# Per-tap folded depthwise weights: full-height zero-padded stationary operands in the expert scratch, with the scratch clear moved behind them

A Trainium2 kernel in raw Bass, reviewed for correctness before it was run.

## The reference

~~~python
import numpy as np
import jax
import jax.numpy as jnp
def _softmax(x, axis=-1):
    return jax.nn.softmax(x, axis=axis)
def _gelu(x):
    return jax.nn.gelu(x, approximate=True)
def _silu(x):
    return jax.nn.silu(x)
def _sigmoid(x):
    return jax.nn.sigmoid(x)
def _layernorm(x, axis=-1, eps=1e-05):
    m = jnp.mean(x, axis=axis, keepdims=True)
    v = jnp.var(x, axis=axis, keepdims=True)
    return (x - m) / jnp.sqrt(v + eps)
def _scatter_add(tgt, idx, src, axis=0):
    return tgt.at[idx].add(src)
def _segment_sum(src, seg, n):
    return jax.ops.segment_sum(src, seg, n)
kernel_name = 'mk_adaln_d1_jaxref_r8_268de6'
def setup_inputs(seed: int=0):
    np.random.seed(seed)
    _w = jnp.asarray
    def _L0_attn_setup():
        import jax, jax.numpy as jnp
        import numpy as np
        B, L, D = (4, 512, 128)
        DS, EXP, DC = (16, 2, 4)
        DI = EXP * D
        K_SYM = max(3, 2 * DC + 1)
        def _linear(x, w, b):
            return jnp.einsum('blc,oc->blo', x, w) + b
        def _dwconv(x, kernel, bias, pad_l, pad_r):
            y = jax.lax.conv_general_dilated(x.transpose(0, 2, 1), kernel, window_strides=(1,), padding=[(pad_l, pad_r)], dimension_numbers=('NCH', 'OIH', 'NCH'), feature_group_count=x.shape[-1])
            return y.transpose(0, 2, 1) + bias
        def _rmsnorm(x, w, eps=1e-06):
            scale = jax.lax.rsqrt(jnp.mean(x * x, axis=-1, keepdims=True) + eps)
            return w * x * scale
        key = jax.random.key(seed)
        ks = jax.random.split(key, 12)
        def n(k, shape, s=0.02):
            return jax.random.normal(k, shape, jnp.float32) * s
        return {'x': jax.random.normal(ks[0], (B, L, D), jnp.float32), 'norm_w': jnp.ones((D,), jnp.float32), 'in_w': n(ks[1], (2 * DI, D)), 'in_b': jnp.zeros((2 * DI,), jnp.float32), 'dwa_k': n(ks[2], (DI, 1, DC)), 'dwa_b': jnp.zeros((DI,), jnp.float32), 'A': n(ks[3], (DI, DS)), 'Bm': n(ks[4], (DS, DI)), 'sym_k': n(ks[5], (DI, 1, K_SYM)), 'sym_b': jnp.zeros((DI,), jnp.float32), 'pw_w': n(ks[6], (DI, DI)), 'pw_b': jnp.zeros((DI,), jnp.float32), 'ha_w': n(ks[7], (DI // 2, DI)), 'ha_b': jnp.zeros((DI // 2,), jnp.float32), 'hb_w': n(ks[8], (DI // 2, DI)), 'hb_b': jnp.zeros((DI // 2,), jnp.float32), 'fuse_w': n(ks[9], (DI, DI)), 'fuse_b': jnp.zeros((DI,), jnp.float32), 'out_w': n(ks[10], (D, DI)), 'out_b': jnp.zeros((D,), jnp.float32)}
    _L0_attn_in = _L0_attn_setup()
    def _L0_ffn_setup():
        import jax, jax.numpy as jnp
        import numpy as np
        NUM_EXPERTS = 160
        TOP_K = 8
        ROUTED_SCALE = 2.5
        HIDDEN = 128
        INTER = 64
        key = jax.random.key(seed)
        ks = jax.random.split(key, 7)
        B, S = (1, 256)
        return {'hidden_states': jax.random.normal(ks[0], (B, S, HIDDEN), dtype=jnp.float32), 'router_w': jax.random.normal(ks[1], (NUM_EXPERTS, HIDDEN), dtype=jnp.float32) * 0.02, 'expert_bias': jnp.zeros((NUM_EXPERTS,), dtype=jnp.float32), 'w_gate': jax.random.normal(ks[2], (NUM_EXPERTS, INTER, HIDDEN), dtype=jnp.float32) * 0.02, 'w_down': jax.random.normal(ks[3], (NUM_EXPERTS, HIDDEN, INTER), dtype=jnp.float32) * 0.02, 'w_gate_shared': jax.random.normal(ks[4], (INTER, HIDDEN), dtype=jnp.float32) * 0.02, 'w_down_shared': jax.random.normal(ks[5], (HIDDEN, INTER), dtype=jnp.float32) * 0.02}
    _L0_ffn_in = _L0_ffn_setup()
    _L0_c = _w((lambda *s: np.random.randn(*s).astype(np.float32) * 0.05)(4, 128))
    _L0_wmod = _w((lambda *s: np.random.randn(*s).astype(np.float32) * 0.05)(128, 6 * 128) * 128 ** (-0.5))
    _d = {'L0_attn_x': _L0_attn_in['x'], 'L0_attn_norm_w': _L0_attn_in['norm_w'], 'L0_attn_in_w': _L0_attn_in['in_w'], 'L0_attn_in_b': _L0_attn_in['in_b'], 'L0_attn_dwa_k': _L0_attn_in['dwa_k'], 'L0_attn_dwa_b': _L0_attn_in['dwa_b'], 'L0_attn_A': _L0_attn_in['A'], 'L0_attn_Bm': _L0_attn_in['Bm'], 'L0_attn_sym_k': _L0_attn_in['sym_k'], 'L0_attn_sym_b': _L0_attn_in['sym_b'], 'L0_attn_pw_w': _L0_attn_in['pw_w'], 'L0_attn_pw_b': _L0_attn_in['pw_b'], 'L0_attn_ha_w': _L0_attn_in['ha_w'], 'L0_attn_ha_b': _L0_attn_in['ha_b'], 'L0_attn_hb_w': _L0_attn_in['hb_w'], 'L0_attn_hb_b': _L0_attn_in['hb_b'], 'L0_attn_fuse_w': _L0_attn_in['fuse_w'], 'L0_attn_fuse_b': _L0_attn_in['fuse_b'], 'L0_attn_out_w': _L0_attn_in['out_w'], 'L0_attn_out_b': _L0_attn_in['out_b'], 'L0_ffn_router_w': _L0_ffn_in['router_w'], 'L0_ffn_expert_bias': _L0_ffn_in['expert_bias'], 'L0_ffn_w_gate': _L0_ffn_in['w_gate'], 'L0_ffn_w_down': _L0_ffn_in['w_down'], 'L0_ffn_w_gate_shared': _L0_ffn_in['w_gate_shared'], 'L0_ffn_w_down_shared': _L0_ffn_in['w_down_shared'], 'L0_c': _L0_c, 'L0_wmod': _L0_wmod}
    _x0 = _d['L0_attn_x']
    _d['L0_attn_x'] = jax.random.normal(jax.random.fold_in(jax.random.key(seed), 1), (4, 512, 128), dtype=_x0.dtype)
    del _x0
    return _d
def reference(L0_attn_x, L0_attn_norm_w, L0_attn_in_w, L0_attn_in_b, L0_attn_dwa_k, L0_attn_dwa_b, L0_attn_A, L0_attn_Bm, L0_attn_sym_k, L0_attn_sym_b, L0_attn_pw_w, L0_attn_pw_b, L0_attn_ha_w, L0_attn_ha_b, L0_attn_hb_w, L0_attn_hb_b, L0_attn_fuse_w, L0_attn_fuse_b, L0_attn_out_w, L0_attn_out_b, L0_ffn_router_w, L0_ffn_expert_bias, L0_ffn_w_gate, L0_ffn_w_down, L0_ffn_w_gate_shared, L0_ffn_w_down_shared, L0_c, L0_wmod):
    def _L0_attn_ref(x, norm_w, in_w, in_b, dwa_k, dwa_b, A, Bm, sym_k, sym_b, pw_w, pw_b, ha_w, ha_b, hb_w, hb_b, fuse_w, fuse_b, out_w, out_b):
        import jax, jax.numpy as jnp
        import numpy as np
        B, L, D = (4, 512, 128)
        DS, EXP, DC = (16, 2, 4)
        DI = EXP * D
        K_SYM = max(3, 2 * DC + 1)
        def _linear(x, w, b):
            return jnp.einsum('blc,oc->blo', x, w) + b
        def _dwconv(x, kernel, bias, pad_l, pad_r):
            y = jax.lax.conv_general_dilated(x.transpose(0, 2, 1), kernel, window_strides=(1,), padding=[(pad_l, pad_r)], dimension_numbers=('NCH', 'OIH', 'NCH'), feature_group_count=x.shape[-1])
            return y.transpose(0, 2, 1) + bias
        def _rmsnorm(x, w, eps=1e-06):
            scale = jax.lax.rsqrt(jnp.mean(x * x, axis=-1, keepdims=True) + eps)
            return w * x * scale
        residual = x
        h = _rmsnorm(x, norm_w)
        h = _linear(h, in_w, in_b)
        gate, val = (h[..., :DI], h[..., DI:])
        gate = jax.nn.sigmoid(gate)
        a = _dwconv(val, dwa_k, dwa_b, 1, 2)
        a = jnp.einsum('bld,ds->bls', a, A)
        a = jnp.einsum('bls,sd->bld', a, Bm)
        b = _dwconv(val, sym_k, sym_b, K_SYM // 2, K_SYM // 2)
        b = jax.nn.silu(b)
        b = _linear(b, pw_w, pw_b)
        a = _linear(a, ha_w, ha_b)
        b = _linear(b, hb_w, hb_b)
        y = jnp.concatenate([a, b], axis=-1)
        y = _linear(y, fuse_w, fuse_b)
        y = gate * y
        y = _linear(y, out_w, out_b)
        return residual + y
    def _L0_ffn_ref(hidden_states, router_w, expert_bias, w_gate, w_down, w_gate_shared, w_down_shared):
        import jax, jax.numpy as jnp
        import numpy as np
        NUM_EXPERTS = 160
        TOP_K = 8
        ROUTED_SCALE = 2.5
        HIDDEN = 128
        INTER = 64
        B, S, H = hidden_states.shape
        x = hidden_states.reshape(-1, H)
        T = x.shape[0]
        logits = x @ router_w.T + expert_bias[None, :]
        probs = jax.nn.sigmoid(logits)
        top_w, top_idx = jax.lax.top_k(probs, TOP_K)
        top_w = top_w / (jnp.sum(top_w, axis=-1, keepdims=True) + 1e-09)
        top_w = top_w * ROUTED_SCALE
        combine = jnp.zeros((T, NUM_EXPERTS), dtype=x.dtype)
        combine = combine.at[jnp.arange(T)[:, None], top_idx].set(top_w)
        h1 = jax.nn.silu(jnp.einsum('th,eih->eti', x, w_gate))
        h1w = h1 * combine.T[:, :, None]
        routed = jnp.einsum('eti,ehi->th', h1w, w_down)
        shared = jax.nn.silu(x @ w_gate_shared.T) @ w_down_shared.T
        return (routed + shared).reshape(B, S, H)
    x = L0_attn_x
    mod = (_silu(L0_c) @ L0_wmod).reshape(L0_c.shape[0], 6, 1, -1)
    sa, ca, ga, sb, cb, gb = (mod[:, 0], mod[:, 1], mod[:, 2], mod[:, 3], mod[:, 4], mod[:, 5])
    ga = (2 * (ga >= 0) - 1) * jnp.maximum(jnp.abs(ga), 0.25)
    gb = (2 * (gb >= 0) - 1) * jnp.maximum(jnp.abs(gb), 0.25)
    h = _layernorm(x, axis=-1) * (1 + ca) + sa
    x = x + ga * _L0_attn_ref(h, L0_attn_norm_w, L0_attn_in_w, L0_attn_in_b, L0_attn_dwa_k, L0_attn_dwa_b, L0_attn_A, L0_attn_Bm, L0_attn_sym_k, L0_attn_sym_b, L0_attn_pw_w, L0_attn_pw_b, L0_attn_ha_w, L0_attn_ha_b, L0_attn_hb_w, L0_attn_hb_b, L0_attn_fuse_w, L0_attn_fuse_b, L0_attn_out_w, L0_attn_out_b)
    h = _layernorm(x, axis=-1) * (1 + cb) + sb
    x = x + gb * _L0_ffn_ref(h, L0_ffn_router_w, L0_ffn_expert_bias, L0_ffn_w_gate, L0_ffn_w_down, L0_ffn_w_gate_shared, L0_ffn_w_down_shared)
    return x
_drawn_inputs = setup_inputs
def setup_inputs(seed=0):
    import zlib
    import numpy as np
    out = dict(_drawn_inputs(seed))
    spreads = {'L0_attn_norm_w': (1.0, 0.6),
     'L0_attn_in_b': (0.0, 0.8),
     'L0_attn_dwa_b': (0.0, 0.8),
     'L0_attn_sym_b': (0.0, 0.8),
     'L0_attn_pw_b': (0.0, 0.8),
     'L0_attn_ha_b': (0.0, 0.8),
     'L0_attn_hb_b': (0.0, 0.8),
     'L0_attn_fuse_b': (0.0, 0.8),
     'L0_attn_out_b': (0.0, 1.67),
     'L0_ffn_expert_bias': (0.0, 0.8)}
    factors = {'L0_attn_in_w': 8.0,
     'L0_attn_dwa_k': 8.0,
     'L0_attn_A': 8.0,
     'L0_attn_Bm': 8.0,
     'L0_attn_sym_k': 8.0,
     'L0_attn_pw_w': 8.0,
     'L0_attn_ha_w': 8.0,
     'L0_attn_hb_w': 8.0,
     'L0_attn_fuse_w': 8.0,
     'L0_attn_out_w': 8.0,
     'L0_ffn_router_w': 8.0,
     'L0_ffn_w_gate': 8.0,
     'L0_ffn_w_down': 8.0,
     'L0_ffn_w_gate_shared': 8.0,
     'L0_ffn_w_down_shared': 8.0}
    for name, (base, spread) in spreads.items():
        noise = np.random.default_rng([zlib.crc32(name.encode()), seed]).standard_normal(out[name].shape)
        drawn = base * np.exp(spread * noise) if base else spread * noise
        out[name] = jnp.asarray(drawn.astype(out[name].dtype))
    for name, factor in factors.items():
        out[name] = (out[name] * factor).astype(out[name].dtype)
    return out
~~~

## The kernel before

This version failed with a data race:

~~~text
PsumBankConflict: PSUM bank conflict (core 0): PE WRITE(bank4) and the earlier PE WRITE(bank4) both use PSUM bank 4, partitions 0-31, and nothing orders them: the earlier instruction is PE instruction #88 and engine PE is only synchronized with PE instructions through #25. PSUM collision: two Tensor Engine matmuls from different row tiles (stationary operands at SBUF partitions 0 and 32, tiling mode 32x128) write the same PSUM bank quadrant (partitions 0-127 and 0-127) without ordering. The PE array runs different row tiles of one tiling mode concurrently; on trn2 this is NRT error 1004 (PSUM_COLLISION) at 4 or more fp32 columns per matmul and silently wrong sums at 1-2 columns. Order the two with a semaphore wait, or put them on different banks. (neuron-cc's scheduler fences such pairs, in a pass concourse does not run; Tile serializes the accesses to each PSUM bank.)
Prior Instruction I-8120 :  PE Matmult wait:S[fold3_sb]>=1 out=[dt.float32@bank4_set:[[512, 128], [1, 256]]] in=[dt.float32@pool_d_set+512:[[3072, 32], [1, 256]], dt.float32@pool_d_set+384:[[3072, 32], [1, 128]]] start_tensor_calc=True stop_tensor_calc=True tile_size=(32, 128) tile_position=(0, 0) 
Current Instruction I-8121 :  PE Matmult out=[dt.float32@bank4_set+256:[[512, 128], [1, 256]]] in=[dt.float32@pool_d_set+98816:[[3072, 32], [1, 256]], dt.float32@pool_d_set+98688:[[3072, 32], [1, 128]]] start_tensor_calc=True stop_tensor_calc=True tile_size=(32, 128) tile_position=(32, 0)  update:S[wk_ps]++1
~~~

Parts that the change does not touch are left out, as marked.

~~~python
from contextlib import ExitStack
import concourse.bass as bass
from concourse import mybir
F32 = mybir.dt.float32
F16 = mybir.dt.float16
I32 = mybir.dt.int32
U32 = mybir.dt.uint32
ALU = mybir.AluOpType
ACT = mybir.ActivationFunctionType
AX = mybir.AxisListType
P = 128
B, L, D = 4, 512, 128
DI = 2 * D
ML = DI // P
DS, DC = 16, 4
KS = 9
PADL = KS // 2
NT = L // P
E, TOPK, INTER = 160, 8, 64
ROUTED_SCALE = 2.5
PAIRS = E // 2
WS = 16.0
ES = 64.0
PARTS = 2
CPP = B // PARTS
TPP = CPP * NT
CAP = CPP * L
T0 = 64
XROWS = E * CAP
GP = 4
STATIC = PAIRS // GP
OTILES = 128
OG = 8
OVER = OTILES // OG
STEPS = STATIC + OVER
YROWS = XROWS + OTILES * T0
XRING = 4
GRING = 2
PIECE = 8
NPIECE = 2 * PAIRS // PIECE
STAGING = 2
ON_POOL = 8
ZCOLS = 2048
NEWTON = 12
MAGIC = float(3 * 2 ** 22)
BITS = 1597463007.0
V = {}
_at = 0
for _n, _w in (("norm_w", 1), ("in_b", 4), ("dwa_b", ML), ("sym_b", ML), ("pw_b", ML),
               ("ha_b", 1), ("hb_b", 1), ("dwa_k", ML * DC), ("sym_k", ML * KS), ("A", ML * DS), ("BmT", ML * DS),
               ("cT", B), ("jcol", 1), ("phalf", 1), ("iota", E)):
    V[_n] = (_at, _w)
    _at += _w
NV = _at
M = {}
# ... lines 56 to 60 left out
NM = _at
C = {}
# ... lines 63 to 66 left out
NCST = _at
# ... lines 68 to 120 left out
def build(nc, x, vecs, mats, wmod_d, outT_d, consts, rows, frow_d, symT, sdT, idf_c, wg, wd, out):
    xs = [nc.dram_tensor(f"xs{h}", (XROWS, 2 * D), F16, kind="Internal").ap() for h in range(PARTS)]
    ys = [nc.dram_tensor(f"ys{h}", (YROWS, D), F32, kind="Internal").ap() for h in range(PARTS)]
    with ExitStack() as ctx:
        def sb(name, shape, dt=F32):
            return ctx.enter_context(nc.sbuf_tensor(name, shape, dt))
        def sem(name):
            return ctx.enter_context(nc.semaphore(name))
        bank = [ctx.enter_context(nc.psum_tensor(f"bank{i}", [P, 512], F32)) for i in range(8)]
        A0, A1, A2, A3, TB, UB, Y0, Y1 = bank
        A0h, TBh = A0[:].bitcast(F16), TB[:].bitcast(F16)
        wg_h, wg_l = sb("wg_h", [P, PAIRS * P], F16), sb("wg_l", [P, PAIRS * P], F16)
        wd_h, wd_l = sb("wd_h", [P, PAIRS * P], F16), sb("wd_l", [P, PAIRS * P], F16)
# ... lines 134 to 138 left out
        wc_h, wc_l = sb("wc_h", [P, KS * DI], F16), sb("wc_l", [P, KS * DI], F16)
        wa_h, wa_l = sb("wa_h", [P, DC * DI], F16), sb("wa_l", [P, DC * DI], F16)
        wb_h, wb_l = sb("wb_h", [P, ML, DI], F16), sb("wb_l", [P, ML, DI], F16)
        wof = sb("wof", [P, ML, D])
# ... lines 143 to 190 left out
        tab = [sb(f"tab{i}", [1, 3, OTILES], I32) for i in range(PARTS)]
        xg = [pool_a[:, 512 * i:512 * (i + 1)].bitcast(F16).rearrange("p (q d) -> p q d", q=GP) for i in range(XRING)]
        xT = [pool_a[:, 2048 + 512 * i:2560 + 512 * i].bitcast(F16).rearrange("p (a s) -> p a s", a=2)
              for i in range(2)]
        mat = pool_a
        pool_b = sb("pool_b", [P, 2048])
        ysb = [pool_b[:, 1024 * i:1024 * (i + 1)].rearrange("p (q d) -> p q d", d=D) for i in range(2)]
        zero, wmod = pool_b[:, 0:ZCOLS // 2].bitcast(F16), pool_b[:, 1024:1024 + 6 * D]
        frow = pool_b[0:1, 1024 + 6 * D:2048]
        pool_c = sb("pool_c", [P, 2048])
        stage_sb = [pool_c[:, 1024 * i:1024 * (i + 1)] for i in range(STAGING)]
        yg = [pool_c[:, 1024 * i:1024 * (i + 1)].rearrange("p (k d) -> p k d", k=TOPK) for i in range(GRING)]
        zo, ot = sb("zo", [P, D]), [sb(f"ot{i}", [P, D]) for i in range(2)]
        pool_d = sb("pool_d", [P, 3072])
        g32 = [pool_d[:, 512 * i:512 * (i + 1)] for i in range(2)]
        go_h = [pool_d[:, 1024 + 256 * i:1280 + 256 * i].bitcast(F16) for i in range(2)]
        go_l = [pool_d[:, 1536 + 256 * i:1792 + 256 * i].bitcast(F16) for i in range(2)]
        bd_all = pool_d[:, 2048:3072].bitcast(F16)
        bd_h = [bd_all[:, 512 * i:512 * (i + 1)].rearrange("p (q s) -> p q s", q=GP) for i in range(2)]
        bd_l = [bd_all[:, 1024 + 512 * i:1536 + 512 * i].rearrange("p (q s) -> p q s", q=GP) for i in range(2)]
        gmat, qmat = pool_d[:, 0:P], pool_d[:, P:P + DI]
        wzT, waf = pool_d[:, 384:512], pool_d[:, 512:768]
        ak, a1, bm4 = (pool_d[:, 768 + i * DI:768 + (i + 1) * DI].rearrange("p (m k) -> p m k", m=ML) for i in range(3))
        bzc, byc, jbc = (pool_d[:, 1536 + 64 * i:1600 + 64 * i] for i in range(3))
        scol = pool_d[:, 1728:1856].rearrange("p (m k) -> p m k", m=ML)
        one64, jb = pool_d[0:1, 1856:1920], pool_d[:, 1920:1921]
        def v(name, i=0, n=1):
            at = V[name][0] + i
            return vec[:, at:at + n]
        def m(name, i=0, n=None):
            at, w = M[name]
            return mat[:, at + i:at + (w if n is None else i + n)]
        def k(name, rows=P):
            at, w = C[name]
            return cst[0:rows, at:at + w]
        ebias, outb = brow[:, 0:E], brow[:, E:E + D]
        s = {n: sem(n) for n in (
            "ld_vec ld_wmod ld_mat ld_outT ld_cst ld_rows ld_frow ld_sym ld_sd ld_idf x_in0 x_in1 zeroed0 zeroed1 "
            "zset pads one_set silu_c scb_set mod_ps mod_half mod_set wof_set wo_hi wo_lo gout_set rout_hi rout_set "
            "ak_set fold1 fold1_sb jb_set fold2 fold2_sb fold3 fold3_sb cols_set wk_ps wa_hi wa_lo rows_ps rows_hi rows_lo "
            "wb_ps wb_hi wb_lo scol_set sc_ps sc_hi sc_lo nws_set winf_set win_hi win_lo sym_set wc_hi wc_lo "
            "small_hi small_lo rr_hi rr_lo piece_sc piece_hi lo_pool lo_dve "
            "stats aggr t1_set newton h_set sq_set u_set base_set hr_hi hr_lo hnT_ps hnT_set conv_ps s_hi s_lo gate_ps gate_set "
            "y_ps gy_set g_hi g_lo o_ps x2_set stats2 aggr2 t2_set h2_set hl_hi hl_lo h2T_ps h2T_set lg_ps pr_set sh_ps sh_hi sh_lo "
            "mx_set rp_set mask_set rk_ps key_set kx_set idx_set cnt_set wk_set sm_set sme_set rs_set wt_set sd_ps t3_set res_set "
            "tbl tbl_ps tbl_ps2 tab_set sel_set one_e "
            "tr_ps xT_set up_ps s32_set gm_set gh_set lo_set dn_ps y_set st_y0 st_y1 scat0 scat1 scat2 scat3 "
            "gath0 gath1 yw comb_read z_set ot_set out_st0 out_st1"
        ).split()}
        ld_piece = [sem(f"ld_piece{i}") for i in range(STAGING)]
        ld_x = [sem(f"ld_x{i}") for i in range(XRING)]
        wpiece = [wg[:, i * 1024:(i + 1) * 1024] for i in range(NPIECE // 2)] + \
                 [wd[:, i * 1024:(i + 1) * 1024] for i in range(NPIECE // 2)]
        xv = x.rearrange("b (n p) d -> b p n d", p=P)
        ov = out.rearrange("b (n p) d -> (b n) p d", p=P)
        def bc(ap, n):
            return ap.rearrange("p (t o) -> p t o", o=1).broadcast_to([P, ap.shape[1], n])
        def modr(c, j, n=NT):
            return mod[:, c:c + 1, j * D:(j + 1) * D].broadcast_to([P, n, D])
        def row(c, j):
# ... lines 251 to 261 left out
        def _(sp):
# ... lines 263 to 287 left out
            for i in range(STAGING):
                load_piece(i)
            sp.wait_ge(s["zset"], 1)
            clear(0)
            for i in range(STAGING, 8):
# ... lines 293 to 346 left out
                    for n in range(3):
                        load(h_, n)
                if i == STATIC - 3:
                    sp.wait_ge(s["tab_set"], h_ + 1)
                if i + 3 < STEPS:
                    load(h_, i + 3)
                if i >= 2:
                    store(h_, i - 2)
            def comb(h_, t):
                n = h_ * TPP + t
                sp.wait_ge(s["ot_set"], n + 1)
                sp.dma_start(ov[n], ot[n % 2][:]).then_inc(s[f"out_st{n % 2}"], 16)
            walk(nothing, nothing, nothing, nothing, step, comb)
            for i in range(2):
                sp.wait_ge(s[f"out_st{i}"], 16 * PARTS * TPP // 2)
        @block.gpsimd
        def _(pool):
            g = nc.gpsimd
            g.memset(pool_d[:, 768:1921], 0.0).then_inc(s["pads"], 1)
            g.memset(zero, 0.0).then_inc(s["zset"], 1)
            g.memset(hnT[:], 0.0).then_inc(s["pads"], 1)
            g.memset(bd_all, 0.0).then_inc(s["pads"], 1)
            g.memset(ones_e[:], 1.0).then_inc(s["one_e"], 1)
            pool.wait_ge(s["pads"], 1)
            for i in (4, 36):
                g.memset(one64[:, i:i + 1], 1.0).then_inc(s["one_set"], 1)
            def piece(a, b):
                for i in range(a, min(b, ON_POOL)):
                    at = slice(i % (NPIECE // 2) * 1024, (i % (NPIECE // 2) + 1) * 1024)
                    hi, lo = (wg_h, wg_l) if i < NPIECE // 2 else (wd_h, wd_l)
                    pool.wait_ge(s["piece_hi"], i + 1)
                    g.tensor_tensor(lo[:, at], stage_sb[i % STAGING], hi[:, at], ALU.subtract).then_inc(s["lo_pool"], 1)
            def att(c, n):
                if n == 11:
                    h_ = c // CPP
                    if c % CPP == 0:
                        pool.wait_ge(s[f"zeroed{h_}"], 16 * 2 * (T0 * 2 * D // ZCOLS))
                    pool.wait_ge(s["hl_lo"], c + 1)
                    pool.wait_ge(s["idx_set"], c + 1)
                    for t in range(c * NT, c * NT + NT):
                        for q in range(TOPK):
                            g.indirect_dma_start(xs[h_], bass.IndirectOffsetOnAxis(ap=idx[:, t, q:q + 1], axis=0),
                                                 hl[c % 2][:, t - c * NT, :], None).then_inc(s[f"scat{c}"], 16)
            def comb(h_, t):
                n = h_ * TPP + t
                if t == 0:
                    last = h_ * STEPS + STEPS - 1
                    for q in (last - 1, last):
                        pool.wait_ge(s[f"st_y{q % 2}"], landed(q, 2, True))
                    if h_ == 0:
                        pool.wait_ge(s["lo_pool"], ON_POOL)
                        pool.wait_ge(s["lo_dve"], NPIECE - ON_POOL)
                if n >= GRING:
                    pool.wait_ge(s["comb_read"], n - GRING + 1)
                for q in range(TOPK):
                    g.indirect_dma_start(yg[n % GRING][:, q, :], None, ys[h_],
# ... lines 403 to 406 left out
        def _(act):
            a = nc.scalar.activation
            def rows_of(b):
                act.wait_ge(s["mod_ps"], 2 * b + 1)
                a(mod[:, b, 0:512], TB[:], ACT.Copy).then_inc(s["mod_half"], 1)
                act.wait_ge(s["mod_ps"], 2 * b + 2)
                a(mod[:, b, 512:768], UB[:, 0:256], ACT.Copy).then_inc(s["mod_half"], 1)
            def setup(n):
                if n == 0:
                    act.wait_ge(s["ld_vec"], 16)
                    a(sct[:], v("cT", 0, B), ACT.Silu).then_inc(s["silu_c"], 1)
                    rows_of(0)
                elif n == 2:
# ... lines 420 to 426 left out
                elif n == 4:
                    act.wait_ge(s["nws_set"], 2)
                    for i, bk in enumerate((TB, UB)):
                        act.wait_ge(s["wk_ps"], i + 1)
                        a(wa_h[:, 512 * i:512 * (i + 1)], bk[:], ACT.Identity, scale=nws[:, 0:1]).then_inc(s["wa_hi"], 1)
                    act.wait_ge(s["rows_ps"], 1)
                    a(rdwa[0:32], Y0[0:32, 256:512], ACT.Copy, scale=WS)
                    a(tmp_h[32:64, 1], Y0[32:64, 256:512], ACT.Copy, scale=WS).then_inc(s["rows_hi"], 1)
                    act.wait_ge(s["wb_ps"], 1)
                    a(wb_h[:].rearrange("p m o -> p (m o)"), Y1[:], ACT.Copy, scale=WS).then_inc(s["wb_hi"], 1)
                elif n == 5:
                    for b in range(1, B):
# ... lines 439 to 443 left out
                    a(sd_h[:], sdf[:], ACT.Copy, scale=ES).then_inc(s["small_hi"], 1)
                    act.wait_ge(s["rout_set"], 1)
                    a(rrtr[0:32], ebias[0:32], ACT.Copy, scale=ES)
                    a(tmp_h[32:64, 2, 0:E], ebias[32:64], ACT.Copy, scale=ES).then_inc(s["rr_hi"], 1)
# ... lines 448 to 456 left out
                    else:
                        a(dst, src, ACT.Copy, scale=ES).then_inc(s["piece_hi"], 1)
            def att(c, n):
                if n == 1:
                    act.wait_ge(s["wof_set"], c + 1)
                    a(wo_h[c % 2][:], wof[:], ACT.Copy, scale=WS * 0.5).then_inc(s["wo_hi"], 1)
                    act.wait_ge(s["gout_set"], c + 1)
                    if c:
                        act.wait_ge(s["rr_lo"], 1)
                        act.wait_ge(s["rout_set"], c)
                    a(rout[0:32, c], gout[0:32], ACT.Copy, scale=WS * WS)
                    a(tmp_h[32:64, 2, 0:D], gout[32:64], ACT.Copy, scale=WS * WS).then_inc(s["rout_hi"], 1)
                    for t in range(NT):
                        act.wait_ge(s["h_set"], c * NT + t + 1)
                        last = a(res[:, c * NT + t, :], h[:, t, :], ACT.Square, scale=D ** -0.5, accum_out=ms[:, t:t + 1])
                    last.then_inc(s["sq_set"], 1)
                elif n == 2:
                    act.wait_ge(s["newton"], NEWTON * (3 * c + 2))
                    for t in range(NT):
                        a(hr_h[:, t, :], h[:, t, :], ACT.Identity, scale=rms[:, t:t + 1]).then_inc(s["hr_hi"], 1)
                elif n == 3:
                    act.wait_ge(s["pads"], 3)
                    act.wait_ge(s["hnT_ps"], c + 1)
                    a(hnT[:, :, PADL:PADL + L], A0h.rearrange("p (a l) -> p a l", a=2), ACT.Copy).then_inc(s["hnT_set"], 1)
                elif n == 4:
                    for q in range(ML):
                        bk = (A1, A2)[q]
                        act.wait_ge(s["conv_ps"], c * ML + q + 1)
                        a(s32[:, q, :], bk[:], ACT.Silu, scale=1.0 / ES)
                        a(s_h[:, q, :], bk[:], ACT.Silu, scale=1.0 / ES).then_inc(s["s_hi"], 1)
                        act.wait_ge(s["gate_ps"], c * ML + q + 1)
                        a(gate[:, q, :], (A3, A0)[q][:], ACT.Tanh, bias=inb2[:, q:q + 1], scale=0.5 / ES)\
                            .then_inc(s["gate_set"], 1)
                elif n == 5:
                    act.wait_ge(s["y_ps"], c * ML + 2)
                    for q in range(ML):
                        act.wait_ge(s["gy_set"], c * ML + q + 1)
                        a(g_h[:, q, :], gy[:, q, :], ACT.Copy).then_inc(s["g_hi"], 1)
                elif n == 7:
                    act.wait_ge(s["h2_set"], c * NT + NT)
                    if c >= 2:
                        act.wait_ge(s[f"scat{c - 2}"], 16 * NT * TOPK)
                    a(hl[c % 2][:, :, 0:D], h[:], ACT.Copy).then_inc(s["hl_hi"], 1)
# ... lines 500 to 510 left out
            def silu(h_, i):
# ... lines 512 to 517 left out
                if i < STATIC:
                    u = UB[:].rearrange("p (q s) -> p q s", q=GP)
                    gq = g32[b].rearrange("p (q s) -> p q s", q=GP)
                    for half in range(2):
                        p_, c_ = slice(64 * half, 64 * half + 64), slice(64 * half, 64 * half + 64)
                        a(gq[p_, :, c_], u[p_, :, c_], ACT.Silu, scale=1.0 / ES)
                        last = a(bd_h[b][p_, :, c_], u[p_, :, c_], ACT.Silu, scale=1.0 / ES)
                    last.then_inc(s["s32_set"], 1)
                else:
                    a(g32[b], UB[:], ACT.Silu, scale=1.0 / ES).then_inc(s["s32_set"], 1)
            def step(h_, i):
                if i < STEPS:
# ... lines 530 to 536 left out
                if i >= 2:
# ... lines 538 to 546 left out
                    else:
                        a(ysb[g % 2][0:64, 0:4].rearrange("p q d -> p (q d)"), Y0[0:64], ACT.Copy, scale=1.0 / ES)
                        a(ysb[g % 2][0:64, 4:8].rearrange("p q d -> p (q d)"), Y1[0:64], ACT.Copy, scale=1.0 / ES)\
                            .then_inc(s["y_set"], 1)
            walk(setup, att, piece, nothing, step, nothing)
        @block.vector
        def _(dve):
# ... lines 554 to 571 left out
            def mod_of(b):
                dve.wait_ge(s["mod_half"], 2 * b + 2)
                gv = mod[:, b].rearrange("p (q j d) -> p q j d", q=2, j=3)
                at = 5 * b
                e.tensor_scalar(gv[:, :, 1, :], gv[:, :, 1, :], 1.0, None, ALU.add).then_inc(s["mod_set"], 1)
                e.tensor_scalar(gsgn, gv[:, :, 2, :], 0.0, 2.0, ALU.is_ge, ALU.mult).then_inc(s["mod_set"], 1)
                dve.wait_ge(s["mod_set"], at + 2)
                e.scalar_tensor_tensor(out=gmag, in0=gsgn, scalar=-1.0, in1=gv[:, :, 2, :], op0=ALU.add, op1=ALU.mult)\
                    .then_inc(s["mod_set"], 1)
                dve.wait_ge(s["mod_set"], at + 3)
                e.tensor_scalar(gmag, gmag, 0.25, None, ALU.max).then_inc(s["mod_set"], 1)
                dve.wait_ge(s["mod_set"], at + 4)
                e.scalar_tensor_tensor(out=gv[:, :, 2, :], in0=gsgn, scalar=-1.0, in1=gmag, op0=ALU.add, op1=ALU.mult)\
                    .then_inc(s["mod_set"], 1)
            def setup(n):
                if n == 0:
                    dve.wait_ge(s["silu_c"], 1)
                    e.tensor_copy(scb, sct[:].rearrange("p (b o) -> p b o", o=1).broadcast_to([P, B, P]))\
                        .then_inc(s["scb_set"], 1)
                elif n == 1:
                    dve.wait_ge(s["pads"], 1)
                    for mm in range(ML):
                        for q in range(DC):
                            e.tensor_scalar(ak[:, mm, 32 * q:32 * q + DS], v("A", mm * DS, DS),
                                            v("dwa_k", mm * DC + q), None, ALU.mult)
                            e.tensor_copy(bm4[:, mm, 32 * q:32 * q + DS], v("BmT", mm * DS, DS))
                        for q in (0, 32):
# ... lines 599 to 606 left out
                elif n == 2:
                    dve.wait_ge(s["ld_mat"], 16)
                    dve.wait_ge(s["mod_set"], 5)
                    e.tensor_scalar(winf[:, 0:DI], m("in_wT", 0, DI), v("norm_w"), ES, ALU.mult, ALU.mult)\
                        .then_inc(s["winf_set"], 1)
                    e.tensor_scalar(winf[:, DI:], m("in_wT", DI, DI), v("norm_w"), ES, ALU.mult, ALU.mult)\
                        .then_inc(s["winf_set"], 1)
                    dve.wait_ge(s["ld_sym"], 16)
                    dve.wait_ge(s["winf_set"], 2)
                    e.tensor_tensor(symr.rearrange("p (q o) -> p q o", q=KS), symr.rearrange("p (q o) -> p q o", q=KS),
                                    winf[:, DI:].rearrange("p (a o) -> p a o", a=1).broadcast_to([P, KS, DI]), ALU.mult)\
                        .then_inc(s["sym_set"], 1)
                    dve.wait_ge(s["win_hi"], 1)
                    e.tensor_tensor(win_l[:], winf[:, 0:DI], win_h[:], ALU.subtract).then_inc(s["win_lo"], 1)
                    dve.wait_ge(s["wc_hi"], 1)
                    dve.wait_ge(s["sym_set"], 1)
                    e.tensor_tensor(wc_l[:], symr, wc_h[:], ALU.subtract).then_inc(s["wc_lo"], 1)
                    dve.wait_ge(s["sc_hi"], 1)
                    e.scalar_tensor_tensor(out=rsym[32:64], in0=A3[32:64, 0:DI], scalar=ES, in1=tmp_h[32:64, 0],
                                           op0=ALU.mult, op1=ALU.subtract).then_inc(s["sc_lo"], 1)
                elif n == 3:
                    dve.wait_ge(s["fold1"], 1)
                    e.tensor_copy(gmat, Y0[:, 0:P])
                    e.tensor_copy(qmat, Y0[:, P:P + DI]).then_inc(s["fold1_sb"], 1)
                    e.tensor_tensor(jb, Y0[:, 384:385], v("hb_b"), ALU.add).then_inc(s["jb_set"], 1)
                    dve.wait_ge(s["fold2"], 1)
                    e.tensor_copy(wzT, Y1[:, 0:P]).then_inc(s["fold2_sb"], 1)
                    for q in range(DC):
                        e.tensor_copy(bzc[32 * q:32 * q + 32, q:q + 1], Y1[32 * q:32 * q + 32, P:P + 1])
                        e.tensor_copy(bzc[32 * q:32 * q + 32, 32 + q:33 + q], Y1[32 * q:32 * q + 32, P:P + 1])
                    dve.wait_ge(s["jb_set"], 1)
                    for q in (4, 36):
                        e.tensor_copy(byc[:, q:q + 1], v("ha_b"))
                        last = e.tensor_copy(jbc[:, q:q + 1], jb)
                    last.then_inc(s["cols_set"], 1)
                    dve.wait_ge(s["fold3"], 1)
                    e.tensor_copy(waf, Y0[:, 0:DI]).then_inc(s["fold3_sb"], 1)
                elif n == 4:
                    for i, bk in enumerate((TB, UB)):
                        dve.wait_ge(s["wa_hi"], i + 1)
                        e.scalar_tensor_tensor(out=wa_l[:, 512 * i:512 * (i + 1)], in0=bk[:], scalar=nws[:, 0:1],
                                               in1=wa_h[:, 512 * i:512 * (i + 1)], op0=ALU.mult, op1=ALU.subtract)\
                            .then_inc(s["wa_lo"], 1)
                    dve.wait_ge(s["rows_hi"], 1)
                    e.scalar_tensor_tensor(out=rdwa[32:64], in0=Y0[32:64, 256:512], scalar=WS, in1=tmp_h[32:64, 1],
                                           op0=ALU.mult, op1=ALU.subtract).then_inc(s["rows_lo"], 1)
                    dve.wait_ge(s["wb_hi"], 1)
                    e.scalar_tensor_tensor(out=wb_l[:].rearrange("p m o -> p (m o)"), in0=Y1[:], scalar=WS,
                                           in1=wb_h[:].rearrange("p m o -> p (m o)"), op0=ALU.mult,
                                           op1=ALU.subtract).then_inc(s["wb_lo"], 1)
# ... lines 657 to 667 left out
            def piece(i0, i1):
                for i in range(max(i0, ON_POOL), i1):
                    at = slice(i % (NPIECE // 2) * 1024, (i % (NPIECE // 2) + 1) * 1024)
                    hi, lo = (wg_h, wg_l) if i < NPIECE // 2 else (wd_h, wd_l)
                    dve.wait_ge(s["piece_hi"], i + 1)
                    e.scalar_tensor_tensor(out=lo[:, at], in0=stage_sb[i % STAGING], scalar=ES, in1=hi[:, at],
                                           op0=ALU.mult, op1=ALU.subtract).then_inc(s["lo_dve"], 1)
            def att(c, n):
                xc = xt[c % 2]
                tiles = slice(c * NT, c * NT + NT)
                h_, t0 = c // CPP, c % CPP * NT
                if n == 0:
# ... lines 680 to 689 left out
                elif n == 1:
                    dve.wait_ge(s["mod_set"], 5 * (c + 1))
                    for t in range(NT):
                        e.scalar_tensor_tensor(out=t1[:, t, :], in0=xc[:, t, :], scalar=mv[:, t, 0:1], in1=row(c, 1),
# ... lines 694 to 699 left out
                    dve.wait_ge(s["ld_rows"], 16)
                    e.tensor_tensor(wof[:], outT[:], modr(c, 2, ML), ALU.mult).then_inc(s["wof_set"], 1)
                    e.tensor_tensor(gout[:], outb, row(c, 2)[0:64], ALU.mult).then_inc(s["gout_set"], 1)
                elif n == 2:
                    dve.wait_ge(s["h_set"], c * NT + NT)
                    e.tensor_tensor(t1[:], h[:], modr(c, 2), ALU.mult).then_inc(s["u_set"], 1)
                    dve.wait_ge(s["wo_hi"], c + 1)
                    e.scalar_tensor_tensor(out=wo_l[c % 2][:], in0=wof[:], scalar=WS * 0.5, in1=wo_h[c % 2][:],
                                           op0=ALU.mult, op1=ALU.subtract).then_inc(s["wo_lo"], 1)
                    dve.wait_ge(s["rout_hi"], c + 1)
                    e.scalar_tensor_tensor(out=rout[32:64, c], in0=gout[32:64], scalar=WS * WS,
                                           in1=tmp_h[32:64, 2, 0:D], op0=ALU.mult, op1=ALU.subtract)\
                        .then_inc(s["rout_set"], 1)
                    dve.wait_ge(s["u_set"], c + 1)
                    e.tensor_tensor(xc[:], t1[:], xc[:], ALU.add).then_inc(s["base_set"], 1)
# ... lines 715 to 809 left out
            def table(h_):
# ... lines 811 to 841 left out
                dve.wait_ge(s["tbl_ps2"], h_ + 1)
                e.tensor_copy(tab[h_][:].rearrange("p a j -> p (a j)"), Y1[0:1, 0:3 * OTILES]).then_inc(s["tab_set"], 1)
                e.tensor_scalar(sel[h_][:], Y1[:, 384:512], v("phalf"), None, ALU.is_equal).then_inc(s["sel_set"], 1)
            def step(h_, i):
                if not 1 <= i <= STEPS:
# ... lines 847 to 853 left out
                if i < STATIC:
                    gq = g32[b].rearrange("p (q s) -> p q s", q=GP)
                    for half in range(2):
                        p_, c_ = slice(64 * half, 64 * half + 64), slice(64 * half, 64 * half + 64)
                        last = e.tensor_tensor(bd_l[b][p_, :, c_], gq[p_, :, c_], bd_h[b][p_, :, c_], ALU.subtract)
                    last.then_inc(s["lo_set"], 1)
# ... lines 860 to 892 left out
        def _(pe):
# ... lines 894 to 900 left out
            def rows_of(b):
                if b:
                    pe.wait_ge(s["mod_half"], 2 * b)
                mm(TB[:], scb[:, b, :], wmod[:, 0:512]).then_inc(s["mod_ps"], 1)
                mm(UB[:, 0:256], scb[:, b, :], wmod[:, 512:768]).then_inc(s["mod_ps"], 1)
            def setup(n):
                if n == 0:
                    pe.wait_ge(s["ld_wmod"], 16)
                    pe.wait_ge(s["scb_set"], 1)
                    rows_of(0)
                elif n == 1:
# ... lines 912 to 919 left out
                    last.then_inc(s["fold1"], 1)
                    for q in range(ML):
                        mm(Y1[:, 0:P], ak[:, q, :], m("inv", q * D, D), start=(q == 0), stop=(q == ML - 1))
                    for q in range(ML):
                        mm(Y1[:, P:P + 1], ak[:, q, :], v("in_b", ML + q), start=(q == 0), stop=False)
                    for q in range(ML):
                        last = mm(Y1[:, P:P + 1], a1[:, q, :], v("dwa_b", q), start=False, stop=(q == ML - 1))
                    last.then_inc(s["fold2"], 1)
                    pe.wait_ge(s["ld_idf"], 16)
                    for q in range(ML):
                        last = turn(A3[0:64, q * P:(q + 1) * P], scol[:, q, :], idf[:])
                    last.then_inc(s["sc_ps"], 1)
                elif n == 3:
                    pe.wait_ge(s["fold1_sb"], 1)
                    pe.wait_ge(s["jb_set"], 1)
                    mm(Y0[:, 0:DI], gmat, m("fuseT", 0, DI)).then_inc(s["fold3"], 1)
                elif n == 4:
                    pe.wait_ge(s["mod_half"], 2)
                    pe.wait_ge(s["fold2_sb"], 1)
                    pe.wait_ge(s["fold3_sb"], 1)
                    for q in range(DC):
                        w = slice(32 * q, 32 * q + 32)
                        last = mm((TB, UB)[q // 2][:, q % 2 * DI:(q % 2 + 1) * DI], wzT[w], waf[w])
                        if q % 2:
                            last.then_inc(s["wk_ps"], 1)
                    pe.wait_ge(s["cols_set"], 1)
                    pe.wait_ge(s["one_set"], 2)
                    pe.wait_ge(s["ld_frow"], 16)
                    mm(Y0[0:64, 256:512], bzc, waf, start=True, stop=False)
                    mm(Y0[0:64, 256:512], byc, m("fuseT", 0, DI), start=False, stop=False)
                    mm(Y0[0:64, 256:512], jbc, m("fuseT", DI, DI), start=False, stop=False)
                    mm(Y0[0:64, 256:512], one64, frow, start=False, stop=True).then_inc(s["rows_ps"], 1)
                    for q in range(ML):
                        last = mm(Y1[:, q * DI:(q + 1) * DI], qmat[:, q * P:(q + 1) * P], m("fuseT", DI, DI))
                    last.then_inc(s["wb_ps"], 1)
                elif n == 5:
                    pe.wait_ge(s["wa_lo"], 2)
                    for b in range(1, B):
                        rows_of(b)
            def taps(q, k0, n, w_h, w_l, bk, start, stop):
                for i in range(n):
                    w = slice(i * DI + q * P, i * DI + (q + 1) * P)
                    last = split(bk[:], (w_h[:, w], w_l[:, w]),
                                 (hnT[:, 0, i + k0:i + k0 + L], hnT[:, 1, i + k0:i + k0 + L]),
                                 start=start and i == 0, stop=stop and i == n - 1)
                return last
            def att(c, n):
# ... lines 967 to 975 left out
                elif n == 4:
# ... lines 977 to 980 left out
                    for q in range(ML):
# ... lines 982 to 986 left out
                        if c and q == 0:
                            pe.wait_ge(s["t3_set"], c)
                        w = slice(q * P, (q + 1) * P)
                        split((A3, A0)[q][:], (win_h[:, w], win_l[:, w]),
                              (hnT[:, 0, PADL:PADL + L], hnT[:, 1, PADL:PADL + L])).then_inc(s["gate_ps"], 1)
                elif n == 5:
# ... lines 993 to 995 left out
                    for q in range(ML):
                        pe.wait_ge(s["s_hi"], c * ML + q + 1)
                        mm((A1, A2)[q][:], rdwa[:, q * P:(q + 1) * P], k("idwa", 64), start=True, stop=False)
                        taps(q, 3, DC, wa_h, wa_l, (A1, A2)[q], False, False)
                    pe.wait_ge(s["s_lo"], c * ML + ML)
                    for q in range(ML):
                        for i in range(ML):
                            w = slice(q * P, (q + 1) * P)
                            last = split((A1, A2)[q][:], (wb_h[:, i, w], wb_l[:, i, w]), (s_h[:, i, :], s_l[:, i, :]),
                                         start=False, stop=(i == ML - 1))
                        last.then_inc(s["y_ps"], 1)
                elif n == 6:
                    pe.wait_ge(s["g_lo"], c * ML + ML)
                    pe.wait_ge(s["wo_lo"], c + 1)
                    pe.wait_ge(s["rout_set"], c + 1)
                    pe.wait_ge(s["gate_set"], c * ML + 1)
                    for t in range(NT):
                        w = slice(t * P, (t + 1) * P)
                        mm(A3[:, w], k("ones2", 64), rout[:, c, :], start=True, stop=False)
                        for i in range(ML):
# ... lines 1016 to 1026 left out
                elif n == 9:
# ... lines 1028 to 1030 left out
                    for t in range(NT):
                        if t % 2 == 0:
                            pe.wait_ge(s["gy_set"], c * ML + t // 2 + 1)
                        w = slice(t * P, (t + 1) * P)
                        dst = (A1, A2)[t // 2][:, t % 2 * E:(t % 2 + 1) * E]
                        mm(dst, k("ones2", 64), rrtr[:], start=True, stop=False)
# ... lines 1037 to 1041 left out
                elif n == 11:
# ... lines 1043 to 1060 left out
                    for t in range(NT):
                        w = slice(t * P, (t + 1) * P)
                        last = split(A3[:, w], (ss_h[:, w], ss_l[:, w]), (sd_h[:], sd_l[:]))
                    last.then_inc(s["sd_ps"], 1)
            def table(h_):
# ... lines 1066 to 1069 left out
                for i, q in enumerate((6, 5, 9)):
                    mm(Y1[0:1, i * OTILES:(i + 1) * OTILES], tcol[:, q:q + 1], idf[:])
                mm(Y1[:, 384:512], par_b[:], idf[:]).then_inc(s["tbl_ps2"], 1)
            at = {}
            def step(h_, i):
                if i < STEPS:
                    g = h_ * STEPS + i
                    r = g % XRING
                    if g == 0:
                        pe.wait_ge(s["mod_half"], 2 * B)
                    else:
                        pe.wait_ge(s["xT_set"], g)
# ... lines 1082 to 1087 left out
                if 1 <= i <= STEPS:
# ... lines 1089 to 1094 left out
                    if n < STATIC:
                        for q in range(GP):
                            w, c_ = slice((n * GP + q) * P, (n * GP + q + 1) * P), slice(q * P, (q + 1) * P)
                            last = split(UB[:, c_], (wg_h[:, w], wg_l[:, w]), (x_[:, 0, c_], x_[:, 1, c_]))
                    else:
                        j0 = (n - STATIC) * OG
# ... lines 1101 to 1129 left out
_W = "L0_attn_"
_F = "L0_ffn_"
def kernel(**inputs):
# ... lines 1133 to 1141 left out
    vecs = np.concatenate([blocks(t) for t in (
        w["norm_w"], w["in_b"], w["dwa_b"], w["sym_b"], w["pw_b"], w["ha_b"], w["hb_b"],
        w["dwa_k"], w["sym_k"], w["A"], w["Bm"].T, a["L0_c"].T)]
        + [p, (p >= 64).astype(np.float32), np.tile(np.arange(E, dtype=np.float32), (P, 1))], 1)
# ... lines 1146 to 1173 left out
    args = [nc.dram_tensor(n, t.shape, mybir.dt.from_np(t.dtype), kind="ExternalInput").ap()
            for n, t in arrays.items()]
    out = nc.dram_tensor("out_dram", (B, L, D), F32, kind="ExternalOutput").ap()
# ... lines 1177 to 1180 left out
~~~

## The change

The four per-tap products that build `wa_h`/`wa_l` used 32-row slices of `wzT` and `waf`, so they ran on different row tiles while sharing a PSUM bank. The new version stores `wzT` as four 128-row blocks, each zero outside its own 32 partitions, so every product is an ordinary 128-row matmul. The larger operand borrows columns of `pool_d` that `bd_all` uses later. GpSimd therefore clears `bd_all` only once the products are done, and the `pads` count drops to two.

~~~diff
--- before.py
+++ after.py
@@ -208,9 +208,9 @@
         bd_all = pool_d[:, 2048:3072].bitcast(F16)
         bd_h = [bd_all[:, 512 * i:512 * (i + 1)].rearrange("p (q s) -> p q s", q=GP) for i in range(2)]
         bd_l = [bd_all[:, 1024 + 512 * i:1536 + 512 * i].rearrange("p (q s) -> p q s", q=GP) for i in range(2)]
         gmat, qmat = pool_d[:, 0:P], pool_d[:, P:P + DI]
-        wzT, waf = pool_d[:, 384:512], pool_d[:, 512:768]
+        wzT, waf = pool_d[:, 2048:2560].rearrange("p (q d) -> p q d", q=DC), pool_d[:, 512:768]
         ak, a1, bm4 = (pool_d[:, 768 + i * DI:768 + (i + 1) * DI].rearrange("p (m k) -> p m k", m=ML) for i in range(3))
         bzc, byc, jbc = (pool_d[:, 1536 + 64 * i:1600 + 64 * i] for i in range(3))
         scol = pool_d[:, 1728:1856].rearrange("p (m k) -> p m k", m=ML)
         one64, jb = pool_d[0:1, 1856:1920], pool_d[:, 1920:1921]
@@ -225,9 +225,9 @@
             return cst[0:rows, at:at + w]
         ebias, outb = brow[:, 0:E], brow[:, E:E + D]
         s = {n: sem(n) for n in (
             "ld_vec ld_wmod ld_mat ld_outT ld_cst ld_rows ld_frow ld_sym ld_sd ld_idf x_in0 x_in1 zeroed0 zeroed1 "
-            "zset pads one_set silu_c scb_set mod_ps mod_half mod_set wof_set wo_hi wo_lo gout_set rout_hi rout_set "
+            "wz_zero bd_zero zset pads one_set silu_c scb_set mod_ps mod_half mod_set wof_set wo_hi wo_lo gout_set rout_hi rout_set "
             "ak_set fold1 fold1_sb jb_set fold2 fold2_sb fold3 fold3_sb cols_set wk_ps wa_hi wa_lo rows_ps rows_hi rows_lo "
             "wb_ps wb_hi wb_lo scol_set sc_ps sc_hi sc_lo nws_set winf_set win_hi win_lo sym_set wc_hi wc_lo "
             "small_hi small_lo rr_hi rr_lo piece_sc piece_hi lo_pool lo_dve "
             "stats aggr t1_set newton h_set sq_set u_set base_set hr_hi hr_lo hnT_ps hnT_set conv_ps s_hi s_lo gate_ps gate_set "
@@ -364,14 +364,17 @@
             g = nc.gpsimd
             g.memset(pool_d[:, 768:1921], 0.0).then_inc(s["pads"], 1)
             g.memset(zero, 0.0).then_inc(s["zset"], 1)
             g.memset(hnT[:], 0.0).then_inc(s["pads"], 1)
-            g.memset(bd_all, 0.0).then_inc(s["pads"], 1)
+            g.memset(wzT, 0.0).then_inc(s["wz_zero"], 1)
             g.memset(ones_e[:], 1.0).then_inc(s["one_e"], 1)
             pool.wait_ge(s["pads"], 1)
             for i in (4, 36):
                 g.memset(one64[:, i:i + 1], 1.0).then_inc(s["one_set"], 1)
             def piece(a, b):
+                if a == 4:
+                    pool.wait_ge(s["wk_ps"], 2)
+                    g.memset(bd_all, 0.0).then_inc(s["bd_zero"], 1)
                 for i in range(a, min(b, ON_POOL)):
                     at = slice(i % (NPIECE // 2) * 1024, (i % (NPIECE // 2) + 1) * 1024)
                     hi, lo = (wg_h, wg_l) if i < NPIECE // 2 else (wd_h, wd_l)
                     pool.wait_ge(s["piece_hi"], i + 1)
@@ -474,9 +477,9 @@
                     act.wait_ge(s["newton"], NEWTON * (3 * c + 2))
                     for t in range(NT):
                         a(hr_h[:, t, :], h[:, t, :], ACT.Identity, scale=rms[:, t:t + 1]).then_inc(s["hr_hi"], 1)
                 elif n == 3:
-                    act.wait_ge(s["pads"], 3)
+                    act.wait_ge(s["pads"], 2)
                     act.wait_ge(s["hnT_ps"], c + 1)
                     a(hnT[:, :, PADL:PADL + L], A0h.rearrange("p (a l) -> p a l", a=2), ACT.Copy).then_inc(s["hnT_set"], 1)
                 elif n == 4:
                     for q in range(ML):
@@ -629,9 +632,12 @@
                     e.tensor_copy(gmat, Y0[:, 0:P])
                     e.tensor_copy(qmat, Y0[:, P:P + DI]).then_inc(s["fold1_sb"], 1)
                     e.tensor_tensor(jb, Y0[:, 384:385], v("hb_b"), ALU.add).then_inc(s["jb_set"], 1)
                     dve.wait_ge(s["fold2"], 1)
-                    e.tensor_copy(wzT, Y1[:, 0:P]).then_inc(s["fold2_sb"], 1)
+                    dve.wait_ge(s["wz_zero"], 1)
+                    for q in range(DC):
+                        last = e.tensor_copy(wzT[32 * q:32 * q + 32, q, :], Y1[32 * q:32 * q + 32, 0:P])
+                    last.then_inc(s["fold2_sb"], 1)
                     for q in range(DC):
                         e.tensor_copy(bzc[32 * q:32 * q + 32, q:q + 1], Y1[32 * q:32 * q + 32, P:P + 1])
                         e.tensor_copy(bzc[32 * q:32 * q + 32, 32 + q:33 + q], Y1[32 * q:32 * q + 32, P:P + 1])
                     dve.wait_ge(s["jb_set"], 1)
@@ -937,10 +943,9 @@
                     pe.wait_ge(s["mod_half"], 2)
                     pe.wait_ge(s["fold2_sb"], 1)
                     pe.wait_ge(s["fold3_sb"], 1)
                     for q in range(DC):
-                        w = slice(32 * q, 32 * q + 32)
-                        last = mm((TB, UB)[q // 2][:, q % 2 * DI:(q % 2 + 1) * DI], wzT[w], waf[w])
+                        last = mm((TB, UB)[q // 2][:, q % 2 * DI:(q % 2 + 1) * DI], wzT[:, q, :], waf)
                         if q % 2:
                             last.then_inc(s["wk_ps"], 1)
                     pe.wait_ge(s["cols_set"], 1)
                     pe.wait_ge(s["one_set"], 2)
~~~

## The check

The check is the build for the chip, then a run in the instruction-level simulator with its race detector on. The run must end, and the outputs must be finite and agree with the reference within bounds. The ways it can end:

A. it passes
B. a data race: two accesses to the same memory (SBUF, PSUM or DRAM) that nothing orders, a PSUM bank conflict among them
C. a semaphore race: a wait that different increments can meet, or an increment or clear that is not ordered with a wait and can change what the wait sees
D. deadlock or hang: instructions wait on each other for ever, whether the build finds the cycle, the simulator stops, or the run times out
E. NaN or inf turns up in an output or on the way
F. wrong values: finite, but they differ from the reference by more than the check allows
G. a read of memory that was never written or still holds another tile's data, or an access out of bounds
H. the build refuses the kernel: no space, an operand or instruction that the hardware rules do not allow, or a check of the builder such as low-precision accumulation
I. the chip stops the program with an error

## The review, before the run

**PSUM conflict.** `wzT[:, q, :]` is [128, 128] and `waf` is [128, 256]. All four products now use one full-height row tile, so the reported 32x128 pairing at partitions 0 and 32 is gone. The PSUM page of the Trainium skill reports that different row tiles of one tiling mode collide in a bank and quadrant; these no longer differ. Each product starts and stops its own group on disjoint 256-column halves, so a second start clearing the bank's bits destroys no partial sum. The other matmuls shown with K below 128 (`one64`, `rdwa`, `ones2`) appear to start at partition 0.

**Algebra.** Block q holds `Y1[32q:32q+32, 0:P]` on its own partitions and zero elsewhere. The 128-row contraction therefore equals the former 32-row one. `waf` is written on all 128 rows from `Y0[:, 0:DI]`, so the zero rows meet finite values.

**`wzT` lifetime.** GpSimd zeroes it (`wz_zero`). DVE waits `wz_zero` 1 and makes four copies, the last incrementing `fold2_sb`. PE waits `fold2_sb` and so learns of the zeros transitively. The existing `gmat`/`qmat` pair already lets a later DVE increment cover an earlier copy.

**Overlap with `bd_all`.** `wzT` is fp32 columns 2048:2560, exactly the `bd_h` half of 2048:3072. `gmat`, `qmat`, `waf`, the padded columns and `scol` lie below 1921. The late clear waits `wk_ps` 2, and PE increments it at q=1 and q=3, two in all. That orders the clear after the PE reads, the DVE copies and the earlier GpSimd memset.

**`bd_all` clear against its users.** No shown line waits on `bd_zero`, and ACT no longer waits for three pads. The remaining order comes from the staging ring. The clear precedes GpSimd's `lo_pool` increments for pieces 4 to 7. With `STAGING = 2`, loading piece 6 must wait for piece 4's low half, and loading piece 9 for piece 7's. ACT waits for those loads before its `piece_hi` work, which should precede its `bd_h` writes. DVE writes `bd_l` after ACT's `s32_set`, and PE reads both later. The load waits themselves are left out.

**The hook.** `if a == 4` fires only if `walk` calls `piece` with that lower bound, and `walk` is left out. If it never fires, `bd_l` off-diagonals are unwritten and `bd_h` keeps fold data. There are 20 pieces, so calls in groups of one, two or four all hit 4. This is the place that deserves the least trust.

**Deadlock.** GpSimd blocks on `wk_ps` before piece 4's low half. PE needs `mod_half` 2, `fold2_sb` and `fold3_sb`, which need ACT through setup 2 and DVE through setup 3. None of these needs `lo_pool` past 4, unless ACT's pieces from 6 on precede its setup 2, or SP issues a setup load behind `load_piece(6)`. Either would be an odd order. `wz_zero` itself depends on nothing.

**Counts.** `pads` now reaches 2. ACT waits 2, which covers `hnT`; GpSimd and DVE wait 1. Only a left-out wait for 3 would hang. The named semaphores, `ld_piece` and `ld_x` come to 154.

**Other setup banks.** Y0 is rewritten for `rows_ps` after `fold3_sb`. Y1 is rewritten for `wb_ps` after `cols_set`, which follows the `bzc` reads of Y1. TB and UB are reused after `wa_lo` 2. All are safe.

**Rules and shapes.** The copies go from [32, 128] to [32, 128] in the same quadrant, with one PSUM input. The memset takes a contiguous three-dimensional view. GpSimd touches only SBUF. No allocation is added.

**Residual risk.** The earlier run stopped in setup, so the later phases are not vouched for by it. The visible fold algebra, hi/lo scales and bank reuse are consistent.

Chances: A 0.65, B 0.12, C 0.01, D 0.07, E 0.02, F 0.06, G 0.04, H 0.02, I 0.01.

Forecast: A

## The result

The version failed with a data race.

~~~text
RaceCondition: Single-core race (core 0)
WRITE(pool_a) without proper synchronization with prior op READ(pool_a) which is DVE instruction #125, but this WRITE is only synchronized with DVE instructions through #124.
Prior Instruction I-6335 : DVE TensorScalarPtr wait:S[mod_set]>=9 out=[dt.float32@mod_set+1024:[[3072, 128], [384, 2], [1, 128]]] in=[dt.float32@pool_a_set+2816:[[3072, 128], [1, 256]], -1, dt.float32@pool_a_set+2560:[[3072, 128], [1, 256]]] op0=AluOpType.add reverse0=False op1=AluOpType.mult reverse1=False apply_transpose=False is_tensor_scalar_addr=False is_scalar_tensor_tensor=True is_tensor_tensor_scan=False negate_second_output=False  update:S[mod_set]++1
Current Instruction I-6338 : DVE TensorScalarPtr out=[dt.float32@pool_a_set+2816:[[3072, 128], [1, 256]]] in=[dt.float32@mod_set+1792:[[3072, 128], [384, 2], [1, 128]], 0, 2] op0=AluOpType.is_ge reverse0=False op1=AluOpType.mult reverse1=False apply_transpose=False is_tensor_scalar_addr=False is_scalar_tensor_tensor=False is_tensor_tensor_scan=False negate_second_output=False  update:S[mod_set]++1
~~~

## The repair

A later version passed the same check. Against the failing version:

~~~diff
--- before.py
+++ after.py
@@ -512,18 +512,20 @@
                     a(ss32, A3[0:INTER, :], ACT.Silu, scale=1.0 / ES)
                     a(ss_h, A3[0:INTER, :], ACT.Silu, scale=1.0 / ES).then_inc(s["sh_hi"], 1)
             def silu(h_, i):
                 g = h_ * STEPS + i
                 act.wait_ge(s["up_ps"], g + 1)
                 if g >= 2:
                     act.wait_ge(s["lo_set"], g - 1)
                     act.wait_ge(s["dn_ps"], g - 1)
                 b = g % 2
+                if g == 0:
+                    act.wait_ge(s["bd_zero"], 1)
                 if i < STATIC:
                     u = UB[:].rearrange("p (q s) -> p q s", q=GP)
                     gq = g32[b].rearrange("p (q s) -> p q s", q=GP)
                     for half in range(2):
                         p_, c_ = slice(64 * half, 64 * half + 64), slice(64 * half, 64 * half + 64)
                         a(gq[p_, :, c_], u[p_, :, c_], ACT.Silu, scale=1.0 / ES)
                         last = a(bd_h[b][p_, :, c_], u[p_, :, c_], ACT.Silu, scale=1.0 / ES)
                     last.then_inc(s["s32_set"], 1)
                 else:
@@ -568,18 +570,20 @@
                     dve.wait_ge(s["newton"], at + 4 + 3 * i)
                     e.scalar_tensor_tensor(out=nq[:], in0=nq[:], scalar=-0.5, in1=nv[:], op0=ALU.mult, op1=ALU.mult)\
                         .then_inc(s["newton"], 1)
                     dve.wait_ge(s["newton"], at + 5 + 3 * i)
                     e.scalar_tensor_tensor(out=dst[:], in0=nq[:], scalar=1.5, in1=dst[:], op0=ALU.add, op1=ALU.mult)\
                         .then_inc(s["newton"], 1)
                 dve.wait_ge(s["newton"], at + NEWTON)
             def mod_of(b):
                 dve.wait_ge(s["mod_half"], 2 * b + 2)
+                if b:
+                    dve.wait_ge(s["mod_set"], 5 * b)
                 gv = mod[:, b].rearrange("p (q j d) -> p q j d", q=2, j=3)
                 at = 5 * b
                 e.tensor_scalar(gv[:, :, 1, :], gv[:, :, 1, :], 1.0, None, ALU.add).then_inc(s["mod_set"], 1)
                 e.tensor_scalar(gsgn, gv[:, :, 2, :], 0.0, 2.0, ALU.is_ge, ALU.mult).then_inc(s["mod_set"], 1)
                 dve.wait_ge(s["mod_set"], at + 2)
                 e.scalar_tensor_tensor(out=gmag, in0=gsgn, scalar=-1.0, in1=gv[:, :, 2, :], op0=ALU.add, op1=ALU.mult)\
                     .then_inc(s["mod_set"], 1)
                 dve.wait_ge(s["mod_set"], at + 3)
                 e.tensor_scalar(gmag, gmag, 0.25, None, ALU.max).then_inc(s["mod_set"], 1)
~~~

## Which parts matter

Each of these was run through the same check:

- only the part of the repair at lines 521 to 521 (from `if i < STATIC:`) of the failing version: failed with a data race, as before
- only the part of the repair at lines 577 to 577 (from `gv = mod[:, b].rearrange("p (q j d) -> p q j d", q=2, j=3)`) of the failing version: passed the check

## Why

The fault is in `mod_of(b)` on the Vector engine, in lines the change did not touch. Each call makes five increments of `mod_set` and works through two scratch tiles, `gsgn` and `gmag`, that have no index in `b`. The last value of it that the function waits for is `at + 4`, with `at = 5 * b`. Its fifth instruction then reads `gsgn` and `gmag`, and nothing in the function waits for that fifth increment.

The message can be placed by arithmetic.

- The prior instruction waits for `mod_set` 9, which is `at + 4` for b=1. Its output, at element 1024 of `mod`, is 768 + 256, the third block of b=1. It is the last instruction of `mod_of(1)` and reads `gsgn` at `pool_a` element 2816.
- The current instruction reads `mod` at element 1792, which is 2·768 + 256. It is the second instruction of `mod_of(2)`, the `is_ge`/`mult` that writes `gsgn` again at element 2816.

The wait for 9 covers the fourth instruction of `mod_of(1)`. That is why the tool says DVE is synchronized with itself through #124, while the read is #125.

On entry `mod_of(2)` waits only for `dve.wait_ge(s["mod_half"], 2 * b + 2)`. ACT makes those increments when it has copied TB and UB. PE's `rows_of` waits for `mod_half`, not for `mod_set`, so no path leads from the fifth instruction of `mod_of(1)` into that wait. This is a write after a read on one engine, and the detector did not count the program order of the two as order.

The neighbouring places hold. `mod_of(1)` is safe after `mod_of(0)`, because setup 2 has `dve.wait_ge(s["mod_set"], 5)`. `gmag` is safe: its rewrite in `mod_of(2)` follows a wait for `at + 2` = 12, which all ten earlier increments must precede. By the same reasoning `mod_of(3)` has the same hole on `gsgn`; the run stopped before it.

`mod_of` was the same in the version before. That run stopped at the `wzT` products in PE's setup 4. PE's later `rows_of` calls stand behind `pe.wait_ge(s["wa_lo"], 2)`, which needs those products, so `mod_of(2)` could not be reached. The change removed the first stop and exposed the next.

The repair that matters is `if b:` with `dve.wait_ge(s["mod_set"], 5 * b)`. At entry exactly 5b increments have been issued, so the wait is met only when the previous call's last read is done. It is a real order, and it adds no cycle because all the increments come earlier on DVE. Alone it passed the check.

The other part, `act.wait_ge(s["bd_zero"], 1)` in `silu`, has nothing to do with this failure: alone it failed as before. It makes the order between the GpSimd clear of `bd_all` and ACT's first `bd_h` writes explicit. The check passes without it, so the detector found that order elsewhere. The staging ring is the likely path, but its load waits are left out and the runs do not prove it.

## On a chip

Probably only the checker objects: the instructions share one in-order VectorE queue, and by the code the first instruction of `mod_of(2)` stands between the read and the rewrite. The Trainium skill's page on VectorE performance modes measured stale data for a read after a write with no semaphore, and found that one intervening instruction removes it. It reports no measurement of a write after a read, so harm is unlikely but not excluded, and no chip run is shown.

## The review in hindsight

The review closed the changed region well: the collision, the `wzT` lifetime and the late clear all held, and its worries about `walk` and `bd_zero` did not decide the result. It also saw that "The earlier run stopped in setup, so the later phases are not vouched for by it."

It then went straight to "The visible fold algebra, hi/lo scales and bank reuse are consistent." That sentence does not ask whether code outside the diff had its same-engine waits. Under "Other setup banks" it followed TB and UB into setup 5 on the PE side and never traced `mod_set` on DVE.

The body of `mod_of` is printed. It shows two scratch names without a `b` index, waits for `at + 2`, `at + 3` and `at + 4`, and a last instruction whose increment nothing at the next entry waits for. PE's `for b in range(1, B)` shows further batches after the first, and the visible waits for complete calls are `mod_set` 5 in setup 2 and 5 * (c + 1) in `att`. Setting the fifth instruction's reads beside the next call's write to `gsgn` would have shown the hole. The 0.12 given to B was too low for a kernel whose next phase the earlier run had not reached.

## What to carry to other kernels

When a repair clears a failure early in a kernel, the run that stopped there did not check the code behind that point, so read the next phase as new code, unchanged lines included. In a helper called once per batch, list the scratch that has no batch index and ask which wait at the next entry covers the last read of it. The detector here did not take program order on VectorE as order, even for a write after a read: a chain that waits between its steps but not after the last can leave the join between two calls open.
